# A change to a kernel

A Trainium2 kernel in raw Bass. Each change is traced through the code before it is run; then its result is given, and at the end why.

## The inputs

From the reference program:

~~~python
kernel_name = 'mk_xattn_ffn_d2_seqx_r4_875f87'
~~~

The reference program's inputs, by name, type and shape:

~~~text
x: float32 [8, 256, 256]
ctx_1024: float32 [8, 256, 256]
mask_BxSxS2_bf0: bool [8, 256, 256]
L0_xattn_Wq: float32 [256, 256]
L0_xattn_Wk: float32 [256, 256]
L0_xattn_Wv: float32 [256, 256]
L0_xattn_Wout: float32 [256, 256]
L0_xattn_b_out: float32 [256]
L0_ffn_Wg: float32 [256, 16]
L0_ffn_bg: float32 [16]
L0_ffn_bias: float32 [16]
L0_ffn_W1: float32 [16, 256, 512]
L0_ffn_b1: float32 [16, 512]
L0_ffn_W2: float32 [16, 512, 256]
L0_ffn_b2: float32 [16, 256]
L1_xattn_Wq: float32 [256, 256]
L1_xattn_bq: float32 [256]
L1_xattn_Wk: float32 [256, 256]
L1_xattn_bk: float32 [256]
L1_xattn_Wv: float32 [256, 256]
L1_xattn_bv: float32 [256]
L1_xattn_Wo: float32 [256, 256]
L1_xattn_bo: float32 [256]
L1_ffn_ln_g: float32 [256]
L1_ffn_ln_b: float32 [256]
L1_ffn_Wr: float32 [256, 7]
L1_ffn_W1: float32 [7, 256, 1024]
L1_ffn_W3: float32 [7, 256, 1024]
L1_ffn_W2: float32 [7, 1024, 256]
L1_ffn_W1s: float32 [256, 1024]
L1_ffn_W3s: float32 [256, 1024]
L1_ffn_W2s: float32 [1024, 256]
~~~

## The kernel

This version passes the check below. Parts that the changes do not touch are left out, as marked.

~~~python
from contextlib import ExitStack, contextmanager
import numpy as np
import concourse.bass as bass
from concourse import mybir
F32 = mybir.dt.float32
F32R = mybir.dt.float32r
BF16 = mybir.dt.bfloat16
I32 = mybir.dt.int32
U32 = mybir.dt.uint32
U8 = mybir.dt.uint8
ALU = mybir.AluOpType
ACT = mybir.ActivationFunctionType
AX = mybir.AxisListType
P = 128
B, S, D = 8, 256, 256
T = B * S
NT = T // P
TPB = S // P
DC = D // P
H = 16
DK = D // H
# ... lines 22 to 27 stand in the diff
G = 4
KT = KS + 2 * G
NG = H // G
ROWS = P // G
MASKED = -1e30
FLOOR = -1e25
E0, F0 = 16, 512
FC0 = F0 // P
W0 = DC * F0 + FC0 * D
NB0 = 2 * T // P + E0
ROWS0 = NB0 * P
E1, F1, CAP = 7, 1024, 732
FC1 = F1 // P
W1C = 2 * DC * P + D
XT = -(-CAP // P)
ROWS1 = E1 * CAP + XT * P
LAST = CAP - (XT - 1) * P
HALF = XT // 2 * P
OUT_OF_RANGE = 1e6
@contextmanager
def signals(nc, resting):
    mine = []
    def signal(name):
        mine.append(nc.alloc_semaphore(name=name))
        return mine[-1]
    yield signal
    nc.clear_and_free_semaphores(mine)
    again = [nc.alloc_semaphore(name=s.name + "_rest", num=s.num) for s in mine]
    while resting:
        nc.release_semaphore(resting.pop())
    resting += again
def alloc(nc, ctx):
    def sb(name, shape, dt=F32):
        return ctx.enter_context(nc.sbuf_tensor(name, shape, dt))
    m = {"resting": []}
    m["xres"] = sb("xres", [P, NT, D])
    m["mv"] = sb("mv", [P, NT, 2])
    m["rstd"] = sb("rstd", [P, NT])
    m["ident"] = sb("ident", [P, P])
    m["identb"] = sb("identb", [P, P], BF16)
    m["ones"] = sb("ones", [P, P])
    m["before"] = sb("before", [P, P])
    m["minus"] = sb("minus", [P, G, S], BF16)
    m["gate"] = sb("gate", [P, 2, NT])
    m["slot"] = sb("slot", [P, 2, NT], U32)
    m["slot_back"] = sb("slot_back", [P, 2, NT], U32)
    m["block_expert"] = sb("block_expert", [P, NB0], I32)
    return m
def setup_block(nc, m):
# ... lines 77 to 101 left out
    act.activation(m["rstd"][:], m["rstd"][:], ACT.Sqrt).then_inc(root_ready, 1)
def primed(eng, *signals):
    for s in signals:
        eng.sem_inc(s, 1)
def done(n):
    return n + 2
def before(n):
    return n + 1
def project_block(nc, m, layer, W, parts_dram, q_from=None, kv_from=None, vals=None, stacks=None, scatter=None, masks=None):
    x, ye = q_from or (None, None)
    kinds = ([1] if kv_from is not None else []) + ([0] if q_from else [])
    tag = f"{layer}" if len(kinds) == 2 else f"{layer}{'qk'[kinds[0]]}"
    ctx = ExitStack()
    with ctx:
        def sb(name, shape, dt=F32):
            return ctx.enter_context(nc.sbuf_tensor(f"{name}_{tag}", shape, dt))
        signal = ctx.enter_context(signals(nc, m["resting"]))
        def sem(name):
            return signal(f"{name}_{tag}")
        def sems(name):
            return [sem(f"{name}{j}") for j in range(2)]
        def sems2(name):
            return [[sem(f"{name}{j}{w}") for w in range(2)] for j in range(2)]
        biased = "bq" in W
        wq, wk, wv = (sb(n, [P, DC, D]) for n in ("wq", "wk", "wv"))
        bqk = sb("bqk", [P, 2, DC])
        bvb = sb("bvb", [P, D])
        cst = sb("cst", [P, 2, DC, S])
        h = sb("h", [P, 2, TPB, D])
        if ye is not None:
            back = sb("back", [P, B, TPB, 2, D])
        stats = sb("row_stats", [P, 2, TPB, 6])
        mean_var = sb("mean_var", [P, 2, TPB, 2])
        rstd = sb("rstd", [P, 2, TPB])
        hT = sb("hT", [P, 2, DC, S])
        full = sb("full", [P, 2, 2, DC, S])
        rest = sb("rest", [P, 2, 2, DC, S])
        parts = sb("cut", [P, 2, 2, PARTS, DC, S], BF16)
        ps = ctx.enter_context(nc.psum_tensor(f"proj_ps_{tag}", [P, 8, 512], F32))
        KB, VB, TB, QB = 0, 2, 4, 6
        w_loaded = sem("w_loaded")
        x_loaded, back_loaded, rows_here = sems("x_loaded"), [sem(f"back_loaded{n}") for n in range(B)], sem("rows_here")
        var_ready, root_ready = sem("var_ready"), sem("root_ready")
        ctx_loaded = sems("ctx_loaded")
        h_ready, turned, hT_ready = sems("h_ready"), sems("turned"), sems("hT_ready")
        k_made, v_made, q_made = sems("k_made"), sems("v_made"), sems("q_made")
        k_taken, v_taken, q_taken = sems("k_taken"), sems("v_taken"), sems("q_taken")
        high_ready, parts_ready, parts_stored = sems2("high_ready"), sems2("parts_ready"), sems2("parts_stored")
        parts_free = sems("parts_free")
        if masks:
            flags = sb("flags", [P, 2, B, TPB, S], U8)
            later = sb("later", [P, 2, TPB, S], BF16)
        slots_filled, stack_loaded, flags_loaded = sem("slots_filled"), sem("stack_loaded"), sem("flags_loaded")
        block = ctx.enter_context(nc.Block())
        matrices = ([(wk, "Wk"), (wv, "Wv")] if 1 in kinds else []) + ([(wq, "Wq")] if 0 in kinds else [])
        weights = 16 * (len(matrices) + (3 if biased else 0))
        def next_one(i, j):
            return (i, 1) if j == 0 else (i + 1, 0)
        @block.sync
        def _(sp):
            def load_ctx(i, j):
                src = kv_from.rearrange("(c p) t -> p c t", p=P)
                at = src[:, :, bass.ds((2 * i + j) * S, S)]
                sp.wait_ge(v_made[j], before(i))
                sp.dma_start(cst[:, j, :, :], at).then_inc(ctx_loaded[j], 16)
            def load_x(part):
                tiles = (slice(0, 2 * TPB), slice(2 * TPB, NT))[part]
                sp.dma_start(m["xres"][:, tiles], x.rearrange("(n p) d -> p n d", p=P)[:, tiles]).then_inc(x_loaded[part], 16)
            if 1 in kinds:
                load_ctx(0, 0)
            for q, (dst, name) in enumerate(matrices):
                sp.dma_start(dst[:], W[name].rearrange("(c p) n -> p c n", p=P)).then_inc(w_loaded, 16)
                if x is not None and q == 0:
                    load_x(0)
            if biased:
                for w, name in enumerate(("bq", "bk")):
                    sp.dma_start(bqk[:, w, :], W[name].rearrange("(c p) -> p c", p=P), allow_slow_non_contiguous=True).then_inc(w_loaded, 16)
                sp.dma_start(bvb[:], W["bv"].partition_broadcast(P)).then_inc(w_loaded, 16)
            if x is not None:
                load_x(1)
            primed(sp, *parts_free)
            def pair(i, more):
                for j in range(2):
                    if more and 1 in kinds:
                        load_ctx(i + 1, j)
                    for w in kinds:
                        sp.wait_ge(parts_ready[j][w], i + 1)
                    for w in kinds:
                        for c in range(DC):
                            dst = parts_dram[w].rearrange("a (c p) t -> c p a t", p=P)[c]
                            sp.dma_start(dst[:, :, bass.ds((2 * i + j) * S, S)], parts[:, j, w, :, c]).then_inc(parts_stored[j][w], 16)
                    for w in kinds:
                        sp.wait_ge(parts_stored[j][w], 16 * DC * (i + 1))
                    sp.sem_inc(parts_free[j], 1)
            if 1 in kinds:
                load_ctx(0, 1)
            with sp.Fori(0, B // 2 - 1) as i:
                pair(i, True)
            pair(B // 2 - 1, False)
        @block.gpsimd
        def _(pool):
            if masks:
                shut = masks[2]
                if x is not None:
                    pool.wait_ge(x_loaded[0], 16)
                for w in range(2):
                    pool.dma_start(flags[:, w], masks[w].rearrange("b (t p) k -> p b t k", p=P)).then_inc(flags_loaded, 16)
                pool.memset(later[:], 0.0)
                pool.drain()
                for t in range(TPB):
                    pool.affine_select(out=later[:, 0, t], in_=later[:, 0, t], compare_op=ALU.is_ge, fill=MASKED,
                                       base=t * P, pattern=[[-1, S]], channel_multiplier=1)
                    pool.affine_select(out=later[:, 1, t], in_=later[:, 1, t], compare_op=ALU.is_ge, fill=MASKED,
                                       base=-t * P, pattern=[[1, S]], channel_multiplier=-1)
                pool.wait_ge(flags_loaded, 32)
                for n in range(B):
                    pool.tensor_scalar(shut[:, :, n], flags[:, :, n], MASKED, None, ALU.mult)
                pool.drain()
                for n in range(B):
                    pool.tensor_tensor(shut[:, :, n], shut[:, :, n], later[:], ALU.add)
            if scatter:
# ... lines 223 to 228 stand in the diff
                pool.wait_ge(slots_filled, 16 * 2 * NT)
# ... lines 230 to 235 stand in the diff
                    if n:
                        pool.wait_ge(back_loaded[n - 1], 16 * 2 * TPB)
                        pool.sem_inc(rows_here, 1)
                pool.wait_ge(back_loaded[B - 1], 16 * 2 * TPB)
                pool.sem_inc(rows_here, 1)
        @block.vector
        def _(dve):
            primed(dve, *h_ready)
            if biased:
                primed(dve, *v_taken)
            if stacks:
                for j in range(2):
                    for g in range(NG):
                        dve.tensor_copy(stacks[1][KS:KT, j, g * G:(g + 1) * G, :], m["minus"][KS:KT])
            def arrive(i, j):
                n = 2 * i + j
                if ye is not None:
                    dve.wait_ge(rows_here, n + 1)
                    for c in range(2):
                        for t in range(TPB):
                            xt = tile_of(n, t)
                            dve.scalar_tensor_tensor(out=xt, in0=back[:, bass.ds(n, 1), t, c, :].rearrange("p a d -> p (a d)"),
                                                     scalar=m["gate"][:, c, bass.ds(n * TPB + t, 1)], in1=xt, op0=ALU.mult, op1=ALU.add)
                        dve.drain()
                else:
                    dve.wait_ge(x_loaded[0], 16)
                    if not isinstance(n, int):
                        dve.wait_ge(x_loaded[1], 16)
                for t in range(TPB):
                    dve.bn_stats(stats[:, j, t, :], tile_of(n, t))
                dve.drain()
                for t in range(TPB):
                    dve.bn_aggr(mean_var[:, j, t, :], stats[:, j, t, :])
                dve.drain()
                dve.tensor_scalar(rstd[:, j], mean_var[:, j, :, 1], LN_EPS, None, ALU.add).then_inc(var_ready, 1)
            def tile_of(n, t):
                return m["xres"][:, bass.ds(n * TPB + t, 1), :].rearrange("p a d -> p (a d)")
            def norm(i, j):
                dve.wait_ge(root_ready, 2 * i + j + 1)
                dve.reciprocal(rstd[:, j], rstd[:, j])
                dve.drain()
                dve.wait_ge(turned[j], before(i))
                for t in range(TPB):
                    last = dve.tensor_scalar(h[:, j, t, :], tile_of(2 * i + j, t), mean_var[:, j, t, 0:1], rstd[:, j, t:t + 1],
                                             ALU.subtract, ALU.mult)
                last.then_inc(h_ready[j], 1)
            def split(i, j, w):
                f, r, pt = full[:, j, w], rest[:, j, w], parts[:, j, w]
                dve.wait_ge(high_ready[j][w], i + 1)
# ... lines 285 to 289 left out
            def pair(i, more):
                for j in range(2):
# ... lines 292 to 298 left out
                    if biased and 1 in kinds:
                        dve.wait_ge(v_made[j], done(i))
                        out = vals[:, bass.ds((2 * i + j) * TPB, TPB), :, :]
# ... lines 302 to 315 left out
        def _(act):
# ... lines 317 to 344 left out
            def pair(i, more):
                for j in range(2):
                    if 1 in kinds:
                        take(i, j, 1, k_made, k_taken, KB)
                        if not biased:
                            act.wait_ge(v_made[j], done(i))
                            act.activation(vals[:, bass.ds((2 * i + j) * TPB, TPB), :, :],
# ... lines 352 to 360 left out
            if stacks:
                for w in kinds:
                    act.wait_ge(parts_stored[0][w], 16 * DC)
                load_stack(act, stacks, 0, parts_dram, 0, stack_loaded)
            pair(B // 2 - 1, False)
            if stacks:
                act.wait_ge(stack_loaded, 16 * 2 * len(STACK_Q))
# ... lines 368 to 410 left out
def load_stack(eng, stacks, j, parts_dram, n, loaded):
    for w in range(2):
        for r, part in enumerate((STACK_Q, STACK_K)[w]):
            src = parts_dram[w, part].rearrange("(h d) t -> d h t", d=DK)[:, :, bass.ds(n * S, S)]
            eng.dma_start(stacks[w][r * DK:(r + 1) * DK, j], src).then_inc(loaded, 16)
# ... lines 416 to 421 left out
def attend_block(nc, m, layer, W, shut, parts_dram, stacks, vals, fill):
    causal = shut is not None
    ctx = ExitStack()
    with ctx:
        def sb(name, shape, dt=F32):
            return ctx.enter_context(nc.sbuf_tensor(f"{name}_{layer}", shape, dt))
        signal = ctx.enter_context(signals(nc, m["resting"]))
        def sem(name):
            return signal(f"{name}_{layer}")
        def sems(name, n=2):
            return [sem(f"{name}{j}") for j in range(n)]
# ... lines 433 to 444 left out
        on = sb("on", [P, 2, TPB, H, DK])
# ... lines 446 to 450 left out
        wo_loaded = sem("wo_loaded")
        bo_loaded, bo_joined, zeros_stored = sem("bo_loaded"), sem("bo_joined"), sem("zeros_stored")
        stacks_loaded = sems("stacks_loaded")
        v_ready = sem("v_ready")
        scored, reduced = sem("scored"), sem("reduced")
        top_ready, top_turned, row_ready = sem("top_ready"), sem("top_turned"), sem("row_ready")
        scoredT, exped, valued, o_ready = sem("scoredT"), sem("exped"), sem("valued"), sem("o_ready")
        o_turned, normed = sem("o_turned"), sem("normed")
        all_turned, all_taken = sem("all_turned"), sem("all_taken")
        out_made, out_taken = sem("out_made"), sem("out_taken")
# ... lines 461 to 498 left out
        def _(pool):
            pool.memset(v[:], 1.0)
            pool.drain()
            def values(n, j):
                for t in range(TPB):
                    last = pool.tensor_copy(v[:, j, t, :, 0:DK], vals[:, bass.ds(n * TPB + t, 1), :, :].rearrange("p a h d -> p (a h) d"))
# ... lines 505 to 511 left out
            pool.tensor_tensor(m["xres"][:], m["xres"][:], bo[:].unsqueeze(1).to_broadcast([P, NT, D]), ALU.add).then_inc(bo_joined, 1)
            zero_parts = [buf.rearrange("r d -> (r d)").rearrange("(p f) -> p f", p=P) for buf in fill]
            def clear_rows(n):
                for part in zero_parts:
                    cols = part.shape[1] // B
                    pool.dma_start(part[:, bass.ds(n * cols, cols)], zeros[:, 0:cols]).then_inc(zeros_stored, 16)
# ... lines 518 to 528 left out
        def _(dve):
# ... lines 530 to 560 left out
            def residual(n):
                dve.wait_ge(out_made, ready(n))
                xt = m["xres"][:, bass.ds(n * TPB, TPB), :]
                dve.tensor_tensor(xt, xt, ps[:, XB, :].rearrange("p (t d) -> p t d", t=TPB), ALU.add).then_inc(out_taken, 1)
            def statistics(n):
                dve.drain()
                for t in range(TPB):
                    dve.bn_stats(stats[:, t, :], m["xres"][:, bass.ds(n * TPB + t, 1), :].rearrange("p a d -> p (a d)"))
            def aggregate(n):
# ... lines 570 to 573 left out
                dve.tensor_copy(m["mv"][:, bass.ds(n * TPB, TPB), :], mv[:])
# ... lines 575 to 630 left out
        def _(pe):
# ... lines 632 to 647 left out
            def closed(n, w, t, lo, hi):
                return shut[:, w, bass.ds(n, 1), t, lo:hi].rearrange("p a k -> p (a k)")
# ... lines 650 to 739 left out
def route_block(nc, m, layer, E, a, hall):
    ctx = ExitStack()
    with ctx:
        def sb(name, shape, dt=F32):
            return ctx.enter_context(nc.sbuf_tensor(f"{name}_r{layer}", shape, dt))
        signal = ctx.enter_context(signals(nc, m["resting"]))
        def sem(name):
            return signal(f"{name}_r{layer}")
        def sems(name, n=2):
            return [sem(f"{name}{j}") for j in range(n)]
        capped = layer == 1
        N2 = 2 * NT
# ... lines 752 to 757 left out
        logits = sb("logits", [P, NT, E])
        left = sb("left", [P, NT, E])
        fall = sb("fall", [P, E])
        rise = sb("rise", [P, E])
        steps = sb("steps", [P, NT])
        upto = sb("upto", [P, E, E])
        blocks = sb("blocks", [P, NB0])
        best = sb("best", [P, 2, NT])
        key = sb("key", [P, NT, E])
        keymax = sb("keymax", [P, NT])
        pick = sb("pick", [P, 2, NT, E])
# ... lines 769 to 771 left out
        full = sb("full", [P, E, NT])
# ... lines 773 to 782 left out
        e2 = sb("e2", [P, NT])
        ps = ctx.enter_context(nc.psum_tensor(f"route_ps_{layer}", [P, 8, 512], F32))
        TB, LB, RB, CB = 0, 2, 3, 4
        w_loaded, const_ready = sem("w_loaded"), sem("const_ready")
        var_ready, root_ready = sem("var_ready"), sem("root_ready")
        h_ready, turned, hT_ready = sems("h_ready"), sems("turned"), sems("hT_ready")
        logits_made = sems("logits_made")
        kept_copy = sems("kept_copy")
        gap_ready, gap_exp = sem("gap_ready"), sem("gap_exp")
        sums_ready, ranks_made = sem("sums_ready"), sem("ranks_made")
# ... lines 793 to 801 left out
        def _(pool):
# ... lines 803 to 808 left out
            small(steps[:], [[P, NT]])
# ... lines 810 to 813 left out
            with pool.Fori(0, B // 2) as i:
                for j in range(2):
                    pool.wait_ge(h_ready[j], done(i))
                    pool.tensor_copy(hall[:, bass.ds((2 * i + j) * TPB, TPB), :], hs[:, j]).then_inc(kept_copy[j], 1)
# ... lines 818 to 829 left out
        def _(pe):
# ... lines 831 to 839 left out
            def pair(i, more):
                for j in range(2):
# ... lines 842 to 846 left out
                    for t in range(TPB):
                        for c in range(DC):
                            last = pe.matmul(ps[:, LB, bass.ds(((2 * i + j) * TPB + t) * E, E)], hT[:, j, c, t * P:(t + 1) * P], wr[:, c, :],
# ... lines 850 to 862 left out
        def _(dve):
# ... lines 864 to 870 left out
            with dve.Fori(0, B // 2) as i:
                for j in range(2):
# ... lines 873 to 875 left out
                    for t in range(TPB):
                        n = (2 * i + j) * TPB + t
                        last = dve.tensor_scalar(dst[:, j, t, :], m["xres"][:, bass.ds(n, 1), :].rearrange("p a d -> p (a d)"),
                                                 m["mv"][:, bass.ds(n, 1), 0], m["rstd"][:, bass.ds(n, 1)], ALU.subtract, ALU.mult)
# ... lines 880 to 887 left out
            made = ps[:, LB, 0:NT * E].rearrange("p (t e) -> p t e", t=NT)
            if capped:
                dve.tensor_copy(logits[:], made)
            else:
                dve.tensor_tensor(logits[:], made, bias[:, 0].unsqueeze(1).to_broadcast([P, NT, E]), ALU.add)
# ... lines 893 to 895 left out
            def over_tiles(ap):
                return ap.unsqueeze(1).to_broadcast([P, NT, E])
            src = logits
            for c in range(2):
                then(dve.tensor_reduce(best[:, c], src[:], AX.X, ALU.max))
                then(dve.tensor_tensor(key[:], src[:], best[:, c].unsqueeze(2).to_broadcast([P, NT, E]), ALU.is_equal))
                then(dve.tensor_tensor(key[:], key[:], over_tiles(fall[:]), ALU.mult))
                then(dve.tensor_reduce(keymax[:], key[:], AX.X, ALU.max))
                then(dve.tensor_tensor(pick[:, c], over_tiles(fall[:]), keymax[:].unsqueeze(2).to_broadcast([P, NT, E]), ALU.is_equal))
# ... lines 905 to 928 left out
            if capped:
# ... lines 930 to 938 left out
                dve.tensor_copy(m["slot_back"][:].rearrange("p c t -> p (c t)"), home[:])
# ... lines 940 to 942 left out
            else:
                then(dve.tensor_copy(load[:], ps[:, CB, 0:E]))
                then(dve.tensor_tensor(full[:], load[:].unsqueeze(2).to_broadcast([P, E, NT]), steps[:].unsqueeze(1).to_broadcast([P, E, NT]), ALU.is_gt))
# ... lines 946 to 953 left out
                dve.tensor_copy(m["slot_back"][:].rearrange("p c t -> p (c t)"), pos[:])
# ... lines 955 to 959 left out
def experts0_block(nc, m, a, xe, ye):
    ctx = ExitStack()
    with ctx:
        def sb(name, shape, dt=F32):
            return ctx.enter_context(nc.sbuf_tensor(f"{name}_e0", shape, dt))
        signal = ctx.enter_context(signals(nc, m["resting"]))
        def sem(name):
            return signal(f"{name}_e0")
        def sems(name, n):
            return [sem(f"{name}{j}") for j in range(n)]
# ... lines 970 to 979 left out
        b_loaded = sem("b_loaded")
        w_loaded, x_loaded, y_stored = sems("w_loaded", RING), sems("x_loaded", RING), sems("y_stored", RING)
        turned, xT_ready, hid_made, hid_ready = sem("turned"), sem("xT_ready"), sem("hid_made"), sem("hid_ready")
        y_made, y_ready, y_free = sem("y_made"), sem("y_ready"), sem("y_free")
# ... lines 984 to 992 left out
        def _(sp):
            sp.dma_start(b1[:], a["b1"]).then_inc(b_loaded, 16)
            sp.dma_start(b2[:].rearrange("p e d -> p (e d)"), a["b2"].rearrange("e d -> (e d)").partition_broadcast(P)).then_inc(b_loaded, 16)
            with sp.Fori(0, NB0 // RING) as i:
                for j in range(RING):
                    n = RING * i + j
                    e = sp.value_load(m["block_expert"][0:1, bass.ds(n, 1)], min_val=0, max_val=E0 - 1)
                    sp.wait_ge(turned, free(n))
                    sp.dma_start(x[:, j], xe[bass.ds(n * P, P), :]).then_inc(x_loaded[j], 16)
                    sp.wait_ge(y_made, free(n))
                    sp.dma_start(w[:, j], a["W_0"][bass.ds(e, 1)].rearrange("a p f -> p (a f)")).then_inc(w_loaded[j], 16)
        @block.gpsimd
        def _(pool):
            lead(pool, y_free, RING)
            def store(i, j):
                n = RING * i + j
                pool.wait_ge(y_ready, ready(n, 2))
                pool.dma_start(ye[bass.ds(n * P, P), :], y[:, j]).then_inc(y_stored[j], 16)
# ... lines 1011 to 1025 left out
        def _(act):
            lead(act, hid_ready, 2)
            act.wait_ge(b_loaded, 32)
            with act.Fori(0, NB0 // RING) as i:
                for j in range(RING):
                    n = RING * i + j
                    e = act.value_load(m["block_expert"][0:1, bass.ds(n, 1)], min_val=0, max_val=E0 - 1)
                    act.wait_ge(hid_made, ready(n, MADE))
                    act.wait_ge(y_made, free(n) + Y_MADE - 2)
                    for f in range(FC0):
                        last = act.activation(hid[:, j % 2, f, :], ps[:, HB + j % 2, f * P:(f + 1) * P], ACT.Relu,
                                              bias=b1[:, bass.ds(e, 1), f])
                    last.then_inc(hid_ready, 1)
        @block.vector
        def _(dve):
# ... lines 1041 to 1048 left out
            def take_sums(i, j):
                n = RING * i + j
                e = dve.value_load(m["block_expert"][0:1, bass.ds(n, 1)], min_val=0, max_val=E0 - 1)
                dve.wait_ge(y_made, ready(n, Y_MADE))
                dve.wait_ge(y_free, free(n))
                dve.tensor_tensor(y[:, j], ps[:, YB + j % 2, 0:D], b2[:, bass.ds(e, 1), :].rearrange("p a d -> p (a d)"),
# ... lines 1055 to 1082 left out
                for f in range(FC0):
                    for c in range(DC):
                        last = pe.matmul(ps[:, HB + j % 2, f * P:(f + 1) * P], w1(j, c, f), xT[:, j % 2, c, :], start=c == 0, stop=c == DC - 1)
                last.then_inc(hid_made, 1)
            def second(i, j):
                n = RING * i + j
                pe.wait_ge(hid_ready, ready(n, 2))
                pe.wait_ge(y_ready, free(n))
                for f in range(FC0):
                    last = pe.matmul(ps[:, YB + j % 2, 0:D], hid[:, j % 2, f, :], w2(j, f), start=f == 0, stop=f == FC0 - 1)
                last.then_inc(y_made, 1)
            def round_of(i, more):
                for j in range(RING):
                    if j + 1 < RING or more:
                        first(*at(i, j + 1))
                    if j + 2 < RING or more:
                        turn(*at(i, j + 2))
                    second(i, j)
            turn(0, 0)
            turn(0, 1)
            first(0, 0)
            with pe.Fori(0, NB0 // RING - 1) as i:
                round_of(i, True)
            round_of(NB0 // RING - 1, False)
def experts1_block(nc, m, a, hall, xe, ye, out):
    ctx = ExitStack()
    with ctx:
        def sb(name, shape, dt=F32):
            return ctx.enter_context(nc.sbuf_tensor(f"{name}_e1", shape, dt))
        signal = ctx.enter_context(signals(nc, m["resting"]))
        def sem(name):
            return signal(f"{name}_e1")
        def sems(name, n=2):
            return [sem(f"{name}{j}") for j in range(n)]
        ROUNDS = XT // 2
        UN = 2 * FC1
        w = sb("w", [P, 2, W1C])
        wp = sb("wp", [P, 2, 2, W1C], F32R)
        x = sb("x", [P, XT, D])
        staged = sb("staged", [P, DC, XT * P])
        xT = sb("xT", [P, 2, DC, XT * P], F32R)
        act_a = sb("act_a", [P, 2, HALF])
        hid = sb("hid", [P, 2, HALF])
        hidp = sb("hidp", [P, 2, 2, HALF], F32R)
        y = sb("y", [P, XT, D])
        back = sb("back", [P, NT, 2, D])
        ps = ctx.enter_context(nc.psum_tensor("e1_ps", [P, 8, 512], F32))
        AB, BB, YB, XB = 0, 2, 4, 7
        assert XT == 6
        w_loaded = sems("w_loaded")
        w_high, w_cut = sem("w_high"), sem("w_cut")
        shared_stored, slots_filled = sem("shared_stored"), sem("slots_filled")
        x_loaded, x_turned, x_staged = sem("x_loaded"), sem("x_turned"), sem("x_staged")
        x_high, x_cut = sem("x_high"), sem("x_cut")
        first_done, silu_ready, mixed = sem("first_done"), sem("silu_ready"), sem("mixed")
        hid_high, hid_cut, second_done = sem("hid_high"), sem("hid_cut"), sem("second_done")
        y_taken = [sem("y_taken_scalar"), sem("y_taken_vector")]
        y_stored, y_free = sem("y_stored"), sem("y_free")
        back_loaded, joined, out_stored = sem("back_loaded"), sem("joined"), sem("out_stored")
        block = ctx.enter_context(nc.Block())
        chunks = a["W_1"].rearrange("e f p n -> (e f) p n")
        class Lot:
            def __init__(self, v, tiles=None):
                self.v, self.tiles = v, tiles
                self.count = XT if tiles is None else len(tiles)
                self.first_row = [0, XT // 2 * P]
                self.rows = [self.count // 2 * P, (self.count // 2 * P) if tiles else CAP - XT // 2 * P]
        SHARED = [range(0, XT), range(XT, NT - XT), range(NT - XT, NT)]
        START = Lot(0, SHARED[0])
        THEN, LAST_LOT = Lot(E1 + 1, SHARED[1]), Lot(E1 + 2, SHARED[2])
        def lots(eng, body):
            body(START, lambda c: c, Lot(1), None)
            body(Lot(1), lambda c: FC1 + c, Lot(2), START)
            with eng.Fori(2, E1 + 1) as v:
                body(Lot(v), lambda c: v * FC1 + c, Lot(v + 1), Lot(v - 1))
            shared = (E1 + 1) * FC1
            body(THEN, lambda c: shared + c % FC1, LAST_LOT, Lot(E1))
            body(LAST_LOT, lambda c: shared + c, None, THEN)
        TURN_AT = {UN // 2 - 2: 0, UN // 2: 1, UN // 2 + 2: 2}
        TURN_LATE = {UN - 5: 0, UN - 4: 1, UN - 3: 2}
        assert len(TURN_AT) == len(TURN_LATE) == ROUNDS
        def turns(lot, u, following):
            r = (TURN_LATE if lot is START else TURN_AT).get(u)
            return r if following and r in rounds_of(following) else None
        def rounds_of(lot):
            return range(lot.count // 2)
        def halves(lot, half):
            return slice(lot.first_row[half], lot.first_row[half] + lot.count // 2 * P)
        def staged_by(lot, half):
            return ((half + 1) * (lot.count // 2) - 1) // 2
        @block.sync
        def _(sp):
            def load(n, c, row):
                sp.wait_ge(w_cut, free(n + c))
                sp.dma_start(w[:, c % 2], chunks[bass.ds(row, 1)].rearrange("a p n -> p (a n)")).then_inc(w_loaded[c % 2], 16)
            load(0, 0, 0)
            for half in range(2):
                t, row = XT + half * THEN.count // 2, E1 * CAP + THEN.first_row[half]
                sp.dma_start(xe[row:row + XT // 2 * P, :].rearrange("(n p) d -> p n d", p=P),
                             hall[:, t:t + XT // 2]).then_inc(shared_stored, 16)
            def body(lot, row, following, previous):
                v = lot.v
                rows_before = FC1 - 2 if lot is START else 2
                for c in range(1, rows_before):
                    load(v * FC1, c, row(c))
                if lot is START:
                    sp.wait_ge(shared_stored, 32)
                    sp.wait_ge(slots_filled, 16 * 2 * NT)
                if lot not in (THEN, LAST_LOT):
                    sp.wait_ge(x_turned, (v + 1) * ROUNDS + 1)
                    sp.dma_start(x[:], xe[bass.ds(v * CAP, XT * P), :].rearrange("(n p) d -> p n d", p=P)).then_inc(x_loaded, 16)
                for c in range(rows_before, FC1 + (following is not None)):
                    load(v * FC1, c, row(c))
            lots(sp, body)
            dst = out.rearrange("(n p) d -> p n d", p=P)
            done_tiles = LAST_LOT.tiles[0]
            sp.wait_ge(joined, 1)
            sp.dma_start(dst[:, 0:done_tiles], m["xres"][:, 0:done_tiles]).then_inc(out_stored, 16)
            sp.wait_ge(joined, 2)
            sp.dma_start(dst[:, done_tiles:NT], m["xres"][:, done_tiles:NT]).then_inc(out_stored, 16)
            sp.wait_ge(out_stored, 32)
        @block.gpsimd
# ... lines 1205 to 1210 stand in the diff
            primed(pool, y_free)
            with pool.Fori(0, E1) as e:
                for taken in y_taken:
                    pool.wait_ge(taken, done(e + 1))
                full = (XT - 1) * P
                pool.dma_start(ye[bass.ds(e * CAP, full), :].rearrange("(n p) d -> p n d", p=P), y[:, 0:XT - 1]).then_inc(y_stored, 16)
                pool.dma_start(ye[bass.ds(e * CAP + full, LAST), :], y[0:LAST, XT - 1]).then_inc(y_stored, 16)
                pool.wait_ge(y_stored, 32 * (e + 1))
# ... lines 1219 to 1224 stand in the diff
        def _(act):
            primed(act, y_taken[0])
            def weights_high(n, c):
                act.wait_ge(w_loaded[c % 2], 16 * ((n + c - c % 2) // 2 + 1) if isinstance(n, int) else 16 * (n // 2 + c // 2 + 1))
                act.wait_ge(second_done, (n + c) * 2 + 2)
                act.activation(wp[:, c % 2, 0], w[:, c % 2], ACT.Copy).then_inc(w_high, 1)
            weights_high(0, 0)
            def rows_high(lot, half):
                act.wait_ge(x_staged, ready(lot.v * ROUNDS + staged_by(lot, half), 1))
                act.activation(xT[:, 0, :, halves(lot, half)], staged[:, :, halves(lot, half)], ACT.Copy).then_inc(x_high, 1)
            def take_y(lot, bank):
                act.wait_ge(second_done, ready(lot.v * UN + UN - 2 + bank, 4))
                last = act.activation(y[:, 2 * bank:2 * bank + 2].rearrange("p n d -> p (n d)"), ps[:, YB + bank], ACT.Copy)
                if bank == 1:
                    last.then_inc(y_taken[0], 1)
            rows_high(START, 0)
            rows_high(START, 1)
            def body(lot, row, following, previous):
                v = lot.v
                for u in range(UN):
                    k, n = v * UN + u, lot.rows[u % 2]
                    act.wait_ge(first_done, ready(k, 1))
                    act.wait_ge(mixed, free(k))
                    act.activation(act_a[:, u % 2, 0:n], ps[:, AB + u % 2, 0:n], ACT.Silu).then_inc(silu_ready, 1)
                    act.wait_ge(mixed, ready(k, 2))
                    act.wait_ge(second_done, k + 3)
                    act.activation(hidp[:, u % 2, 0, 0:n], hid[:, u % 2, 0:n], ACT.Copy).then_inc(hid_high, 1)
                    if u == 0 and previous and not previous.tiles:
                        take_y(previous, 1)
                    if following and u == UN - 2:
                        rows_high(following, 0)
                    if u % 2 == 0 and u // 2 + 1 < FC1 + (following is not None):
                        weights_high(v * FC1, u // 2 + 1)
                    if following:
                        if u == UN - 1:
                            rows_high(following, 1)
                if lot.tiles:
                    act.sem_inc(y_taken[0], 1)
                else:
                    act.wait_ge(y_free, before(v - 1))
                    take_y(lot, 0)
            lots(act, body)
        @block.vector
        def _(dve):
            lead(dve, w_cut, 2)
            lead(dve, mixed, 2)
            lead(dve, x_staged, 1)
            primed(dve, y_taken[1])
            def weights_rest(n, c):
                dve.wait_ge(w_high, ready(n + c))
                dve.tensor_tensor(wp[:, c % 2, 1], w[:, c % 2], wp[:, c % 2, 0].bitcast(F32), ALU.subtract).then_inc(w_cut, 1)
# ... lines 1276 to 1283 left out
            def shared_joins(lot, lo, hi):
                xt = m["xres"][:, lot.tiles[lo]:lot.tiles[lo] + hi - lo].rearrange("p n d -> p (n d)")
                return dve.tensor_tensor(xt, xt, ps[:, YB + lo // 2:YB + hi // 2].rearrange("p b f -> p (b f)"), ALU.add)
            def routed_join(tiles):
                for c in range(2):
                    for t in tiles:
                        xt = m["xres"][:, t]
                        dve.scalar_tensor_tensor(out=xt, in0=back[:, t, c], scalar=m["gate"][:, c, t:t + 1], in1=xt, op0=ALU.mult, op1=ALU.add)
                    if c == 0:
                        dve.drain()
            def finish(lot):
                v = lot.v
                if lot.tiles:
                    dve.drain()
                    dve.wait_ge(second_done, ready(v * UN + UN - 2, 4))
                    shared_joins(lot, 0, 2)
                    dve.wait_ge(second_done, ready(v * UN + UN - 1, 4))
                    shared_joins(lot, 2, lot.count).then_inc(y_taken[1], 1)
                else:
                    dve.wait_ge(second_done, ready(v * UN + UN - 1, 4))
                    dve.wait_ge(y_free, before(v - 1))
                    dve.tensor_copy(y[:, XT - 2], ps[:, YB + 2, 0:D])
                    dve.tensor_copy(y[0:LAST, XT - 1], ps[0:LAST, YB + 2, D:2 * D]).then_inc(y_taken[1], 1)
            for r in rounds_of(START):
                stage(START, r)
                if r == staged_by(START, 0):
                    weights_rest(0, 0)
                    rows_rest(START, 0)
            rows_rest(START, 1)
            def body(lot, row, following, previous):
                v = lot.v
                for u in range(UN):
                    k, n = v * UN + u, lot.rows[u % 2]
                    dve.drain()
                    dve.wait_ge(silu_ready, ready(k))
                    dve.tensor_tensor(hid[:, u % 2, 0:n], act_a[:, u % 2, 0:n], ps[:, BB + u % 2, 0:n], ALU.mult).then_inc(mixed, 1)
                    dve.wait_ge(hid_high, ready(k))
                    dve.tensor_tensor(hidp[:, u % 2, 1, 0:n], hid[:, u % 2, 0:n], hidp[:, u % 2, 0, 0:n].bitcast(F32),
                                      ALU.subtract).then_inc(hid_cut, 1)
                    if u == 0 and previous:
                        finish(previous)
                    if following and u == UN - 2:
                        rows_rest(following, 0)
                    if u % 2 == 0 and u // 2 + 1 < FC1 + (following is not None):
                        weights_rest(v * FC1, u // 2 + 1)
                    if following:
                        if turns(lot, u, following) is not None:
                            stage(following, turns(lot, u, following))
                        if u == UN - 1:
                            rows_rest(following, 1)
                    else:
                        if u == 0:
                            dve.wait_ge(back_loaded, 16 * 2 * NT)
                        if u % 2:
                            routed_join((u - 1, u))
                if not following:
                    dve.drain()
                    dve.sem_inc(joined, 1)
                    finish(lot)
                    dve.drain()
                    dve.sem_inc(joined, 1)
            lots(dve, body)
        PASSES = ((0, 0), (0, 1), (1, 0))
        @block.tensor
        def _(pe):
            lead(pe, x_turned, 1)
            lead(pe, first_done, 1)
            lead(pe, second_done, 4)
            def turn(lot, r):
                if lot in (START, LAST_LOT):
                    src = hall[:, lot.tiles[0]:lot.tiles[0] + lot.count]
                else:
                    src = x
                    if r == 0:
                        pe.wait_ge(x_loaded, 16 * lot.v)
                pe.wait_ge(x_staged, free(lot.v * ROUNDS + r))
                for c in range(DC):
                    for t in range(2):
                        last = pe.transpose(ps[:, XB, (2 * c + t) * P:(2 * c + t + 1) * P], src[:, 2 * r + t, c * P:(c + 1) * P], m["ident"][:])
                last.then_inc(x_turned, 1)
            def first(lot, u):
                v, c, half = lot.v, u // 2, u % 2
                t0, n = lot.first_row[half], lot.rows[half]
                if half == 0:
                    pe.wait_ge(w_cut, ready(v * FC1 + c, 2))
                if c == 0:
                    pe.wait_ge(x_cut, ready(v * 2 + half))
                pe.wait_ge(mixed, free(v * UN + u))
                for b, bank in enumerate((AB, BB)):
                    for d in range(DC):
                        for q, (pw, px) in enumerate(PASSES):
                            last = pe.matmul(ps[:, bank + u % 2, 0:n], wp[:, c % 2, pw, (b * DC + d) * P:(b * DC + d + 1) * P],
                                             xT[:, px, d, t0:t0 + n], start=d == 0 and q == 0, stop=d == DC - 1 and q == len(PASSES) - 1)
                last.then_inc(first_done, 1)
            def second(lot, u):
                v, c, half = lot.v, u // 2, u % 2
                pe.wait_ge(hid_cut, ready(v * UN + u))
                if u == 0:
                    for taken in y_taken:
                        pe.wait_ge(taken, before(v))
                for t in range(lot.count // 2):
                    tile = half * (lot.count // 2) + t
                    rows = min(P, lot.rows[half] - t * P)
                    out = ps[0:rows, YB + tile // 2, tile % 2 * D:(tile % 2 + 1) * D]
                    for q, (pw, px) in enumerate(PASSES):
# ... lines 1389 to 1406 left out
def two_layers(nc, a, out, stop=99):
    with ExitStack() as ctx:
# ... lines 1409 to 1417 left out
        with nc.sbuf_tensor("vals_0", [P, NT, H, DK], F32) as vals, nc.sbuf_tensor("qs_0", stack_shape, BF16) as qs, \
# ... lines 1419 to 1424 left out
        if stop > 3:
            with nc.sbuf_tensor("vals_1", [P, NT, H, DK], F32) as vals:
                with nc.sbuf_tensor("hall_0", [P, NT, D], F32) as hall:
# ... lines 1428 to 1434 left out
        if stop > 6:
            with nc.sbuf_tensor("hall_1", [P, NT, D], F32) as hall:
# ... lines 1437 to 1440 left out
def store_block(nc, m, out):
    with ExitStack() as ctx:
        out_stored = ctx.enter_context(signals(nc, m["resting"]))("out_stored")
        block = ctx.enter_context(nc.Block())
        @block.sync
        def _(sp):
            sp.dma_start(out.rearrange("(n p) d -> p n d", p=P), m["xres"][:]).then_inc(out_stored, 16)
            sp.wait_ge(out_stored, 16)
def lay_out(i):
    c = np.ascontiguousarray
    mask = i["mask_BxSxS2_bf0"]
    a = {
# ... lines 1453 to 1461 left out
        "W_0": c(np.concatenate([
            i["L0_ffn_W1"].reshape(E0, DC, P, F0).transpose(0, 2, 1, 3).reshape(E0, P, DC * F0),
            i["L0_ffn_W2"].reshape(E0, FC0, P, D).transpose(0, 2, 1, 3).reshape(E0, P, FC0 * D)], axis=2)),
# ... lines 1465 to 1470 left out
    a["W_1"] = c(np.concatenate([w1, w3, w2.reshape(E1 + 2, FC1, P, D)], axis=3))
# ... lines 1472 to 1482 left out
~~~

## The check

Each version is built for the chip and then run in the instruction-level simulator with its race detector on. The run must end, and the outputs must be finite and agree with the reference within bounds. A version can fail by a data race, a semaphore race, a deadlock, NaN or inf, wrong values, a read of memory that it has not written, or a refusal by the build. The simulator fills memory that was never written with NaN and refuses most reads of bytes that still belong to an earlier tile.

## Change 1, to the kernel above

~~~diff
--- before.py
+++ after.py
@@ -22,6 +22,7 @@
 HPC = P // DK
 LN_EPS = 1e-5
 PARTS = 3
+IN_FLIGHT = 2
 STACK_Q = (0, 0, 0, 1, 1, 2)
 STACK_K = (0, 1, 2, 0, 1, 0)
 KS = len(STACK_Q) * DK
@@ -223,6 +224,8 @@
                 rows, to = scatter
                 for c in range(2):
                     for t in range(NT):
+                        if c * NT + t >= IN_FLIGHT:
+                            pool.wait_ge(slots_filled, 16 * (c * NT + t + 1 - IN_FLIGHT))
                         pool.indirect_dma_start(to, bass.IndirectOffsetOnAxis(ap=m["slot"][:, c, t:t + 1], axis=0),
                                                 rows[:, t, :], None, bounds_check=to.shape[0] - 1,
                                                 oob_is_err=False).then_inc(slots_filled, 16)
@@ -230,6 +233,8 @@
             if ye is not None:
                 for n in range(B):
                     for t in range(TPB):
+                        if n and t == 0:
+                            pool.wait_ge(back_loaded[n - 1], 16 * TPB)
                         for c in range(2):
                             at = m["slot_back"][:, c, n * TPB + t:n * TPB + t + 1]
                             pool.indirect_dma_start(back[:, n, t, c], None, ye, bass.IndirectOffsetOnAxis(ap=at, axis=0)).then_inc(back_loaded[n], 16)
@@ -1205,6 +1210,8 @@
         def _(pool):
             for c in range(2):
                 for t in range(NT):
+                    if c * NT + t >= IN_FLIGHT:
+                        pool.wait_ge(slots_filled, 16 * (c * NT + t + 1 - IN_FLIGHT))
                     pool.indirect_dma_start(xe, bass.IndirectOffsetOnAxis(ap=m["slot"][:, c, t:t + 1], axis=0),
                                             hall[:, t, :], None, bounds_check=xe.shape[0] - 1,
                                             oob_is_err=False).then_inc(slots_filled, 16)
@@ -1219,6 +1226,8 @@
                 pool.sem_inc(y_free, 1)
             for t in range(NT):
                 for c in range(2):
+                    if 2 * t + c >= IN_FLIGHT:
+                        pool.wait_ge(back_loaded, 16 * (2 * t + c + 1 - IN_FLIGHT))
                     pool.indirect_dma_start(back[:, t, c], None, ye,
                                             bass.IndirectOffsetOnAxis(ap=m["slot_back"][:, c, t:t + 1], axis=0)).then_inc(back_loaded, 16)
         @block.scalar
~~~

### Trace

1. Hunks in order.
- Hunk 1 adds the constant `IN_FLIGHT = 2`, a new module name with no buffer.
- Hunk 2 puts a Pool wait on `slots_filled` before each scatter of `project_block` from the third on. It touches `rows`, `to` and `m["slot"]` only by delaying them.
- Hunk 3 adds one Pool wait on `back_loaded[n - 1]` before the gathers of batch n, for n from 1 to 7.
- Hunk 4 is hunk 2 again in `experts1_block`, on that block's `slots_filled`.
- Hunk 5 waits on the single `back_loaded` of `experts1_block` before each final gather from the third on.

2. Names and sizes. T = 8·256 = 2048, so NT = 16 and TPB = 2. `IN_FLIGHT` is defined at module level and used as a plain integer. No loop the hunks touch is dynamic: `range(2)`, `range(NT)`, `range(B)` and `range(TPB)` all unroll, so every threshold is a constant. No operand, shape or tile changes, so space and operand legality stay as they were.

3. Can hunk 2 wait for an increment not yet issued? Let k = c·16 + t.
- At k = 2 the wait is 16·(2+1−2) = 16, with two DMAs issued and 32 to come.
- At k = 17 it is 256, with 17 issued (272).
- At k = 31 it is 480, with 31 issued (496).
Each threshold lies one DMA below what is issued. Pool needs nothing from another engine to reach it, so no hang arises here.

4. What can meet the wait at k = 2? DMA 0 and DMA 1 were both issued by `pool.indirect_dma_start(...).then_inc(slots_filled, 16)`, with no wait between them. The Trainium skill's DMA page ("Why a DMA increments its semaphore by 16 and not by 1") states that each of the SDMA engines adds its own +1 when its share lands. It says that for two DMAs in flight on one semaphore a smaller threshold can be reached by the later DMA's early completions. Value 16 may therefore be ten increments of DMA 0 and six of DMA 1. The wait has no unique set of increments that satisfies it.

5. Does queue order on Pool settle that? Both DMAs leave one queue, but that does not order their increments. The Trainium skill's DMA page, on two DMAs through the same engine, says that nothing orders DMAs across the 16 engines. Issue order therefore does not close it. At k = 3 the wait is 32 with three issued (48), and DMA 2 may supply part of the 32 while DMA 0 or 1 is incomplete. The same pattern holds through k = 31.

6. Does any data hang on the ambiguous value? The scatters write `to` and read `rows`; the next scatter reuses no buffer freed by the earlier one. The final `pool.wait_ge(slots_filled, 16 * 2 * NT)` asks 512, the full total of 32 DMAs, and remains. The data therefore stays ordered. The ambiguity belongs to the semaphore itself, which is exactly a wait that different increments can meet.

7. Hunk 3. For n = 1, t = 0 the wait is `back_loaded[0] >= 16 * TPB` = 32. Batch 0 issued 2·2 = 4 gathers on that semaphore, 64 in all. Any mix of the four can make 32, again a partial threshold. No hang follows, since all four are issued before it. Before the change, this semaphore was waited only at `16 * 2 * TPB` = 64, its total, and `rows_here` told the Vector engine, so consumers of `back` keep a full wait.

8. Hunk 4 repeats step 3 with `xe`: thresholds 16 to 480 against 32 to 496 issued. Sync's own wait for 512 is a full total and is unaffected. Delaying scatters cannot block Sync for ever, as Pool waits only on its own DMAs there.

9. Hunk 5. With 2t+c = 2 the threshold is 16 after two gathers; with 31 it is 480 after 31. The Vector engine's `dve.wait_ge(back_loaded, 16 * 2 * NT)` asks 512, the total. The Pool waits are partial with two in flight, the same fault as step 4. The gathers follow `pool.wait_ge(y_stored, 32 * (e + 1))`, which is complete for both stores of a trip.

10. Contrast with waits in the printed code. `parts_stored` is asked for 16·DC·(i+1) before `parts_free` is raised, and `w_loaded[c % 2]` is split by parity behind `w_cut`. Both ask for everything issued so far on their semaphore. The new waits are of another kind.

11. Weighing. Values, memory and progress stay right on every schedule, and no hazard to data is found. What remains is a structural ambiguity on four sets of waits, present whatever the timing. The first met is in a `project_block` that scatters or gathers. The forecast is a semaphore race; the remaining doubt is whether the detector objects to a throttle wait that guards no data.

Verdict before the run: it fails with a semaphore race (chance of passing: 17 in 100).

### Result

The version failed with a semaphore race.

~~~text
SemaphoreRace: Pool (I-3436) waits for semaphore $239 slots_filled_1k >= 16, which can be met by Pool (I-3430) (incremented it to 16) and also by Pool (I-3433) (incremented it to 32): on hardware the wait may pass after either.
~~~

## Trying a fix

Step 4 found it: I-3430 and I-3433 are the first two scatters on `slots_filled_1k`, and either can complete the 16 that I-3436 awaits. Steps 7 to 9 name the other places. A repair must make each throttle wait ask for everything already issued on its semaphore.

~~~diff
--- before.py
+++ after.py
@@ -225,6 +225,6 @@
                 for c in range(2):
                     for t in range(NT):
-                        if c * NT + t >= IN_FLIGHT:
-                            pool.wait_ge(slots_filled, 16 * (c * NT + t + 1 - IN_FLIGHT))
+                        if c * NT + t and (c * NT + t) % IN_FLIGHT == 0:
+                            pool.wait_ge(slots_filled, 16 * (c * NT + t))
                         pool.indirect_dma_start(to, bass.IndirectOffsetOnAxis(ap=m["slot"][:, c, t:t + 1], axis=0),
                                                 rows[:, t, :], None, bounds_check=to.shape[0] - 1,
@@ -235,5 +235,5 @@
                     for t in range(TPB):
                         if n and t == 0:
-                            pool.wait_ge(back_loaded[n - 1], 16 * TPB)
+                            pool.wait_ge(back_loaded[n - 1], 16 * 2 * TPB)
                         for c in range(2):
                             at = m["slot_back"][:, c, n * TPB + t:n * TPB + t + 1]
@@ -1211,6 +1211,6 @@
             for c in range(2):
                 for t in range(NT):
-                    if c * NT + t >= IN_FLIGHT:
-                        pool.wait_ge(slots_filled, 16 * (c * NT + t + 1 - IN_FLIGHT))
+                    if c * NT + t and (c * NT + t) % IN_FLIGHT == 0:
+                        pool.wait_ge(slots_filled, 16 * (c * NT + t))
                     pool.indirect_dma_start(xe, bass.IndirectOffsetOnAxis(ap=m["slot"][:, c, t:t + 1], axis=0),
                                             hall[:, t, :], None, bounds_check=xe.shape[0] - 1,
@@ -1227,6 +1227,6 @@
             for t in range(NT):
                 for c in range(2):
-                    if 2 * t + c >= IN_FLIGHT:
-                        pool.wait_ge(back_loaded, 16 * (2 * t + c + 1 - IN_FLIGHT))
+                    if 2 * t + c and (2 * t + c) % IN_FLIGHT == 0:
+                        pool.wait_ge(back_loaded, 16 * (2 * t + c))
                     pool.indirect_dma_start(back[:, t, c], None, ye,
                                             bass.IndirectOffsetOnAxis(ap=m["slot_back"][:, c, t:t + 1], axis=0)).then_inc(back_loaded, 16)
~~~

At k = 2, 4, up to 30 Pool now waits for 16·k, all that k issued DMAs add, and then issues two more. Later increments are ordered after the wait, so none can meet it, and two DMAs at most are in flight. The batch wait asks for all 64. Final totals stay 512 and Pool waits only on issued DMAs. No buffer or semaphore is added; a fault in left-out lines is the small remaining risk. Chance of passing: 95 in 100.

The patched version passed the check.

The pass confirms that waits for everything issued on a semaphore satisfy the detector; the patched version was not run on a chip, and no hunk was tested alone. The patch cures the fault but gives up the sliding window: scatters and final gathers now go in pairs, both complete before the next two. Each batch of `project_block` gathers waits for all 64 of the previous batch, with up to four in flight, so the limit of two stated before the run holds only for the scatters and the final gathers. Asking for everything issued is also not the only repair: a semaphore for each slot in flight would keep the window. The later wait on `back_loaded[n - 1]`, before `rows_here` is raised, is now redundant.

## Why change 1 failed

A wait for at least a count is sound when every increment it does not count is ordered after it, or after those it counts. The checker's message names an increment that breaks this rule: that of I-3433 is ordered neither after the wait of I-3436 nor after the increment of I-3430. The DMA page of the Trainium skill supplies the mechanism, one +1 per engine. Before the change, Pool issued these DMAs freely and waited only for full totals.

On a chip the early pass could let three scatters overlap where two were intended. No data relies on the throttle, since the failing version keeps its full wait for 512, so only the checker objects (a chip was not run).

The trace in hindsight. The forecast was right, by the real cause. Step 4 decided it, step 5 rightly refused queue order as a closure, and step 6 rightly found that no data depends on the wait.

The result settles step 11's doubt: the checker does object to a throttle wait that guards no data. Steps 7, 8 and 9 name the same kind of partial wait elsewhere; the run stopped before showing them. The patched version has none of them: it keeps every semaphore and raises each threshold to all that has been issued on it, waiting before every second DMA in the scatters and final gathers, and for 64 before each later batch.

To carry over. When a wait is added to limit DMAs in flight on a shared semaphore, compare its threshold with the total already issued on that semaphore. If it is lower, check that each DMA left uncounted was issued only after the counted ones had completed; if not, completions of different DMAs can meet the wait. An increment not yet issued must be ordered after the wait or after the counted ones. Where DMAs are issued back to back and a wait is to limit those in flight, it is enough either to wait for the whole total before issuing the next group, or to give each slot in flight its own semaphore.
